# A change to a kernel

A Trainium2 kernel in raw Bass. Each change is traced through the code before it is run; then its result is given, and at the end why.

## The inputs

The reference program's inputs, by name, type and shape:

~~~text
x: float32 [4, 512, 256]
ctx_1024: float32 [4, 512, 256]
g_xattn: float32 [2]
g_ffn: float32 [2]
L0_ffn_gate_w: float32 [32, 256]
L0_ffn_expert_gate: float32 [32, 128, 256]
L0_ffn_expert_up: float32 [32, 128, 256]
L0_ffn_expert_down: float32 [32, 256, 128]
L0_ffn_shared_gate_w: float32 [128, 256]
L0_ffn_shared_up_w: float32 [128, 256]
L0_ffn_shared_down_w: float32 [256, 128]
L1_xattn_w_sim: float32 [768]
L1_xattn_b_sim: float32 [1]
L1_xattn_W_qv: float32 [1024, 256]
L1_xattn_b_qv: float32 [256]
L1_ffn_gate_w: float32 [8, 256]
L1_ffn_gate_bias: float32 [8]
L1_ffn_w1: float32 [8, 256, 256]
L1_ffn_w3: float32 [8, 256, 256]
L1_ffn_w2: float32 [8, 256, 256]
L1_ffn_sw1: float32 [512, 256]
L1_ffn_sw3: float32 [512, 256]
L1_ffn_sw2: float32 [256, 512]
~~~

## The kernel

This version passes the check below. Parts that the changes do not touch are left out, as marked.

~~~python
from contextlib import ExitStack
import concourse.bass as bass
from concourse import mybir
P = 128
BATCH, SEQ, DIM = 4, 512, 256
TOKENS = BATCH * SEQ
TILES = TOKENS // P
TPB = SEQ // P
CH = DIM // P
HEADS, HD = 16, 16
PAIRS = HEADS // 2
BAND = 64
WIN = P + 2 * BAND
# ... lines 14 to 20 left out
FF = 128
WCOLS = 2 * CH * FF + DIM
# ... lines 23 to 40 left out
def gated_xattn_moe_kernel(nc, x_in, kt_in, v_in, ctx_in, ctxt_in, consts_in, gates_in, rw0_in, w0_in,
                           wsim_in, w1row_in, bsim_in, wqv_in, bqv_in, rw1_in, rbias1_in, w1_in, out):
    ctx = ExitStack()
    with ctx:
        def sb(name, shape, dt, scope=ctx):
            return scope.enter_context(nc.sbuf_tensor(name, shape, dt))
        def sem(name):
            return ctx.enter_context(nc.semaphore(name))
        bank = [ctx.enter_context(nc.psum_tensor(f"bank{i}", [P, 512], F32)) for i in range(8)]
        x = sb("x", [P, TILES, DIM], F32)
        consts = sb("consts", [P, P + 2 + TPB * WIN], F32)
        ident = consts[:, 0:P]
        head_mask = consts[:, P:P + 2]
        band_f32 = consts[:, P + 2:P + 2 + TPB * WIN]
        gates = sb("gates", [P, 4], F32)
        tg = sb("tg", [P, 4], F32)
        stats = sb("stats", [P, TILES, 6], F32)
        meanvar = sb("meanvar", [P, TILES, 2], F32)
        varp = sb("varp", [P, TILES], F32)
        minus_half = sb("minus_half", [P, TPB], F32)
        rstd = sb("rstd", [P, TILES], F32)
        a0 = ExitStack()
        kst = sb("kst", [P, PAIRS, KCOLS], F32R, a0)
        kraw = sb("kraw", [P, 2, 896], F32, a0)
        khl0 = sb("khl0", [P, 2, 2, P + WIN], F32R, a0)
        khl1 = sb("khl1", [P, 2, 2, 896], F32R, a0)
        v3 = sb("v3", [P, VTILES, HEADS, VW], BF16, a0)
        vraw = sb("vraw", [P, 2, 5, DIM], F32, a0)
        band = sb("band", [P, TILES, WIN], BF16, a0)
        identb = sb("identb", [P, P], BF16, a0)
        qf = sb("qf", [P, 2, DIM], F32, a0)
        qn = sb("qn", [P, 2, PAIRS, 4, 32], F32R, a0)
        qst = sb("qst", [P, PAIRS, P], F32R, a0)
        qm = sb("qm", [P, 2, 2, PAIRS, P], F32R, a0)
        nmax = sb("nmax", [P, 4, 2], F32, a0)
        prob = sb("prob", [P, 4, 2, WIN], F32, a0)
        pth = sb("pth", [P, 4, 2, WIN], F16, a0)
        ptl = sb("ptl", [P, 4, 2, WIN], F16, a0)
        rden = sb("rden", [P, 2, PAIRS], F32, a0)
        rdeng = sb("rdeng", [P, 2, PAIRS], F32, a0)
        osum = sb("osum", [P, 2, PAIRS, HD], F32, a0)
        a0.close()
        xn = sb("xn", [P, TILES, DIM], F32)
        rt = ExitStack()
        xh = sb("xh", [P, CH, TOKENS], F32R, rt)
        xl = sb("xl", [P, CH, TOKENS], F32R, rt)
        wraw = sb("wraw", [P, 2, WCOLS], F32, rt)
        wh = sb("wh", [P, 2, WCOLS], F32R, rt)
        wl = sb("wl", [P, 2, WCOLS], F32R, rt)
        sil = sb("sil", [P, 2, 512], F32, rt)
        hid = sb("hid", [P, 2, 512], F32, rt)
        hidh = sb("hidh", [P, 2, 512], F32R, rt)
        hidl = sb("hidl", [P, 2, 512], F32R, rt)
        cw = sb("cw", [P, TILES, NB0], F32, rt)
        rraw = sb("rraw", [P, CH, E0], F32, rt)
        rwhl = sb("rwhl", [P, CH, 2 * E0], F32R, rt)
        rbias = sb("rbias", [P, E1], F32, rt)
        lgl = sb("lgl", [P, TILES, E0], F32, rt)
        lg = sb("lg", [P, TILES, E0], F32, rt)
        sc = sb("sc", [P, TILES, E0], F32, rt)
        msc = sb("msc", [P, TILES, E0], F32, rt)
        rep = sb("rep", [P, TILES, E0], F32, rt)
        selw = sb("selw", [P, TILES, E0], F32, rt)
        gs = sb("gs", [P, TILES, 8], F32, rt)
        rank = sb("rank", [P, TILES, 8], F32, rt)
        cmp = sb("cmp", [P, TILES, 8], F32, rt)
        top8 = sb("top8", [P, TILES, 8], F32, rt)
        rsum = sb("rsum", [P, TILES], F32, rt)
        rrec = sb("rrec", [P, TILES], F32, rt)
        rmx = sb("rmx", [P, TILES], F32, rt)
        rt.close()
        a1 = ExitStack()
        craw = sb("craw", [P, CH, SEQ], F32, a1)
        ctxh = sb("ctxh", [P, CH, SEQ], F32R, a1)
        ctxl = sb("ctxl", [P, CH, SEQ], F32R, a1)
        traw = sb("traw", [P, TPB, DIM], F32, a1)
        tokh = sb("tokh", [P, TPB, DIM], F32R, a1)
        tokl = sb("tokl", [P, TPB, DIM], F32R, a1)
        enc = sb("enc", [P, 3, CH, SEQ], F32, a1)
        ench = sb("ench", [P, 3, CH, SEQ], F32R, a1)
        encl = sb("encl", [P, 3, CH, SEQ], F32R, a1)
# ... lines 122 to 128 stand in the diff
        hql = sb("hql", [P, CH, SEQ], F32R, a1)
        prod = sb("prod", [P, CH, SEQ], F32, a1)
        prodh = sb("prodh", [P, CH, SEQ], F32R, a1)
        prodl = sb("prodl", [P, CH, SEQ], F32R, a1)
        wqv = sb("wqv", [P, 4 * CH, DIM], F32, a1)
        wqh = sb("wqh", [P, 3 * CH, DIM], F32R, a1)
        wql = sb("wql", [P, 3 * CH, DIM], F32R, a1)
        w14 = sb("w14", [P, CH, DIM], F32, a1)
        wsim = sb("wsim", [P, 2, CH], F32, a1)
        w1row = sb("w1row", [P, DIM], F32, a1)
        bqv = sb("bqv", [P, DIM], F32, a1)
        bqvg = sb("bqvg", [P, DIM], F32, a1)
        bsim = sb("bsim", [P, 1], F32, a1)
        junk = sb("junk", [P, DIM], F32, a1)
        rterm = sb("rterm", [P, TPB], F32, a1)
        nm1 = sb("nm1", [P, TPB], F32, a1)
        den1 = sb("den1", [P, TPB], F32, a1)
        rd1 = sb("rd1", [P, TPB], F32, a1)
        msim = sb("msim", [P, TPB], F32, a1)
        mx1 = sb("mx1", [P, 1], F32, a1)
        gmx1 = sb("gmx1", [P, 1], F32, a1)
        ngmx1 = sb("ngmx1", [P, 1], F32, a1)
        eb = sb("eb", [P, TPB], F32, a1)
        ebs = sb("ebs", [P, 1], F32, a1)
        ebt = sb("ebt", [P, 1], F32, a1)
        ebr = sb("ebr", [P, 1], F32, a1)
        batt = sb("batt", [P, TPB], F32, a1)
        hbar = sb("hbar", [P, CH], F32, a1)
        a1.close()
        s_const = sem("const_loaded")
        s_bandf = sem("band_loaded")
        s_gates = sem("gates_loaded")
        s_x = [sem(f"x_loaded{b}") for b in range(BATCH)]
        s_kraw = sem("kraw_loaded")
        s_vraw = [sem(f"vraw_loaded{i}") for i in range(2)]
        s_tg = sem("tanh_ready")
        s_band = sem("band_ready")
        s_identb = sem("identb_ready")
        s_ln = [sem(f"ln_stats{i}") for i in range(4)]
        s_lnp = [sem(f"ln_rsqrt{i}") for i in range(4)]
        s_fill = sem("pool_filled")
        s_khi = sem("k_hi")
        s_klo = sem("k_lo")
        s_kst0 = [sem(f"k_stacked0_{g}_") for g in range(4)]
        s_kst = [None] + [sem(f"k_stacked{i}") for i in (1, 2)]
        s_va = sem("v_parts_act")
        s_vd = sem("v_parts_dve")
        s_qn = sem("q_hi")
        s_ql = sem("q_lo")
        s_tq = sem("q_transposed")
        s_qst = sem("q_stacked")
        s_qm = sem("q_masked")
        s_s = sem("scores_ready")
        s_nm = sem("max_ready")
        s_p = sem("probs_ready")
        s_pt = sem("probs_transposed")
        s_pth = sem("pt_hi")
        s_ptl = sem("pt_lo")
        s_pv = sem("pv_done")
        s_rr = sem("rden_ready")
        s_o = sem("o_summed")
        s_os = sem("o_scaled")
        s_xa = sem("x_attended")
        class Moe:
            def __init__(self, n):
                def s(name):
                    return sem(f"{name}{n}")
                self.rload = s("router_loaded")
                self.rhi = s("router_hi")
                self.rlo = s("router_lo")
                self.xn = s("xn_ready")
                self.tr = s("xn_transposed")
                self.xh = s("xh_ready")
                self.xl = s("xl_ready")
# ... lines 203 to 219 left out
        s_a1 = {n: sem("a1_" + n) for n in (
            "par", "bq", "wq", "wqs", "wq2", "ctx_t", "ctx", "chi", "clo", "thi", "tlo", "xn", "tr", "enc", "ehi", "elo",
            "a", "ahi", "alo", "r", "sim", "nm", "p", "rd", "pn", "pt", "pth", "ptl", "msim", "mx", "gmx", "ngmx", "eb", "ebt",
# ... lines 223 to 229 left out
        def s_bank(k, par):
            return bank[TURN_BANKS[(10 * par + S_TURN[k]) % 4]]
        def q_bank(h, par):
            return bank[TURN_BANKS[(10 * par + Q_TURN[h]) % 4]]
# ... lines 234 to 241 left out
        def q_transpose(pe, t, h, par, to):
            pe.wait_ge(s_ql, t + 1)
            for j in range(4):
                src = f32(qn[:, par, 4 * h + j].rearrange("p a b -> p (a b)"))
                mm = pe.transpose(to[:, j * P:(j + 1) * P], src, ident)
            mm.then_inc(s_tq, 1)
        def attention_tensor(pe):
            pe.wait_ge(s_const, 16)
            for h in range(2):
                q_transpose(pe, 0, h, 0, bank[TURN_BANKS[2 + h]])
            def step(t, k, par, last):
                u = 8 * t + k
                if not last:
# ... lines 255 to 268 left out
                    for hh in range(2):
                        ks = kst[:, k, 128 * t:128 * t + WIN] if isinstance(t, int) else kst[:, k, bass.ds(128 * t, WIN)]
                        mm = pe.matmul(sp[:, hh * WIN:(hh + 1) * WIN], qm[:, par, hh, k, :], ks,
                                       start=False, stop=True, skip_group_check=True)
                    mm.then_inc(s_s, 1)
# ... lines 274 to 276 left out
                if late(u, 3) and not (isinstance(u, int) and u - 3 >= UNITS):
# ... lines 278 to 280 left out
                    for hh in range(2):
                        for kb in range(2):
                            mm = pe.transpose(bank[2 + (k + 1) % 2][:, hh * WIN + kb * P:hh * WIN + kb * P + P],
                                              prob[:, (k + 1) % 4, hh, kb * P:(kb + 1) * P], ident)
                    mm.then_inc(s_pt, 1)
                if late(u, 5):
# ... lines 287 to 295 left out
                    for hh in range(2):
                        head = 2 * kk + hh
                        o = bank[6 + kk // 4][:, (head % 8) * VW:(head % 8 + 1) * VW]
                        n = 0
                        for kb in range(2):
# ... lines 301 to 304 left out
                            for part in (pth, ptl):
                                mm = pe.matmul(o, part[:, (k + 3) % 4, hh, kb * P:(kb + 1) * P], vv,
                                               start=(n == 0), stop=(n == 3))
                                n += 1
                    mm.then_inc(s_pv, 1)
# ... lines 310 to 360 left out
        def attention_scalar(act):
            k_hi(0)
            act.wait_ge(s_gates, 16)
            nc.scalar.activation(tg[:, :], gates[:, :], ACT.Tanh).then_inc(s_tg, 1)
            v_act(0, 0)
            q_stack(act, 0, 0, bank[TURN_BANKS[2]])
            q_stack(act, 0, 1, bank[TURN_BANKS[3]])
            k_hi(1)
            def step(t, k, par, last):
                u = 8 * t + k
                if late(u, 3) and not (isinstance(u, int) and u - 3 >= UNITS):
# ... lines 372 to 374 left out
                    nc.scalar.activation(pth[:, (k + 1) % 4], bank[2 + (k + 1) % 2][:, :].rearrange("p (a b) -> p a b", a=2),
# ... lines 376 to 381 left out
                for hh in range(2):
                    e = nc.scalar.activation(prob[:, k % 4, hh, :], s_bank(k, par)[:, hh * WIN:(hh + 1) * WIN], ACT.Exp,
                                             bias=nmax[:, k % 4, hh:hh + 1])
# ... lines 385 to 405 left out
        def attention_vector(dve):
# ... lines 407 to 420 left out
            def o_sum(t, h):
# ... lines 422 to 425 left out
                ov = bank[6 + h][:, 0:8 * VW].rearrange("p (a b) -> p a b", a=8)
# ... lines 427 to 430 left out
                nc.vector.tensor_scalar(rdeng[:, h, :], rden[:, h, :], tg[:, 0:1], None, ALU.mult).then_inc(s_o, 1)
# ... lines 432 to 441 left out
            def step(t, k, par, last):
# ... lines 443 to 457 left out
                if late(u, 4) and not (isinstance(u, int) and u - 4 >= UNITS):
                    dve.wait_ge(s_pth, u - 3)
                    nc.vector.tensor_tensor(ptl[:, k % 4], bank[2 + k % 2][:, :].rearrange("p (a b) -> p a b", a=2),
# ... lines 461 to 558 left out
        def ln_norm(dve, n, b, ready):
            dve.wait_ge(s_lnp[n], 2 * b + 2)
            for t in range(TPB * b, TPB * b + TPB):
                op = nc.vector.tensor_scalar(xn[:, t, :], x[:, t, :], meanvar[:, t, 0:1], rstd[:, t:t + 1],
                                             ALU.subtract, ALU.mult)
            op.then_inc(ready, 1)
        def moe_prep_tensor(pe, L, m):
            ne = (E0, E1)[L]
            def transposes(b):
                pe.wait_ge(m.xn, b + 1)
                if b >= 2:
                    pe.wait_ge(m.xl, 2 * (b - 1))
                for c in range(CH):
                    for j in range(TPB):
                        mm = pe.transpose(bank[2 * (b % 2) + c][:, j * P:(j + 1) * P],
                                          xn[:, TPB * b + j, c * P:(c + 1) * P], ident)
                    mm.then_inc(m.tr, 1)
            def logits(b):
                pe.wait_ge(m.xl, 2 * (b + 1))
                for t in range(TPB * b, TPB * b + TPB):
                    lo = bank[4 + t // 8][:, (t % 8) * 2 * ne:(t % 8 + 1) * 2 * ne]
                    n = 0
                    for c in range(CH):
                        for part in (xh, xl):
                            mm = pe.matmul(lo, part[:, c, t * P:(t + 1) * P], rwhl[:, c, 0:2 * ne],
                                           start=(n == 0), stop=(n == 3))
                            n += 1
                mm.then_inc(m.lg, 1)
# ... lines 587 to 592 left out
        def moe_tensor(pe, L, m, nb):
            def gate_up(v, b, par):
# ... lines 595 to 600 left out
                for half, ready in ((0, m.gate), (1, m.up)):
                    if half == 1 and late(v, 2):
                        pe.wait_ge(m.h, v - 1)
                    o = bank[2 * half + vp]
                    n = 0
                    for c in range(CH):
                        w = slice((CH * half + c) * FF, (CH * half + c + 1) * FF)
                        for wp, xp in ((wh, xh), (wh, xl), (wl, xh)):
                            mm = pe.matmul(o[:, :], wp[:, par, w], xp[:, c, b * SEQ:(b + 1) * SEQ],
                                           start=(n == 0), stop=(n == 5))
                            n += 1
                    mm.then_inc(ready, 1)
            def down(v, b, par):
# ... lines 614 to 619 left out
                for j in range(TPB):
                    o = bank[4 + 2 * vp + j // 2][:, (j % 2) * DIM:(j % 2 + 1) * DIM]
                    n = 0
                    for hp, wp in ((hidh, wh), (hidh, wl), (hidl, wh)):
                        mm = pe.matmul(o, hp[:, vp, j * P:(j + 1) * P], wp[:, par, 2 * CH * FF:WCOLS],
                                       start=(n == 0), stop=(n == 2))
                        n += 1
                mm.then_inc(m.y, 1)
# ... lines 628 to 642 left out
        def moe_scalar(act, L, m, nb):
# ... lines 644 to 648 left out
            def step(v, b):
# ... lines 650 to 653 left out
                nc.scalar.activation(sil[:, vp], bank[vp][:, :], ACT.Silu).then_inc(m.sil, 1)
# ... lines 655 to 672 left out
        def moe_vector(dve, L, m, nb, routing):
            def add(v, e, b):
# ... lines 675 to 678 left out
                for j in range(TPB):
                    t = TPB * b + j
                    w = cw[:, t, e:e + 1] if isinstance(e, int) else cw[:, t, bass.ds(e, 1)]
                    op = nc.vector.scalar_tensor_tensor(
                        out=x[:, t, :], in0=bank[4 + 2 * vp + j // 2][:, (j % 2) * DIM:(j % 2 + 1) * DIM],
                        scalar=w, in1=x[:, t, :], op0=ALU.mult, op1=ALU.add)
                op.then_inc(m.acc, 1)
            def step(v, e, b):
# ... lines 687 to 691 left out
                nc.vector.tensor_tensor(hid[:, vp], sil[:, vp], bank[2 + vp][:, :], ALU.mult).then_inc(m.h, 1)
# ... lines 693 to 732 left out
        def moe_prep_vector(dve, L, m):
            n = 1 + 2 * L
            ne = (E0, E1)[L]
            if L == 0:
                ln_norm(dve, n, 0, m.xn)
# ... lines 738 to 741 left out
            for b in range(BATCH):
                if b + 1 < BATCH and (L == 0 or b + 1 == BATCH - 1):
                    ln_norm(dve, n, b + 1, m.xn)
                for c in range(CH):
                    dve.wait_ge(m.xh, 2 * b + c + 1)
                    cols = slice(b * SEQ, (b + 1) * SEQ)
                    nc.vector.tensor_tensor(xl[:, c, cols], bank[2 * (b % 2) + c][:, :], f32(xh[:, c, cols]),
                                            ALU.subtract).then_inc(m.xl, 1)
        def moe_prep_scalar(act, L, m):
# ... lines 751 to 753 left out
            for b in range(BATCH):
                for c in range(CH):
                    act.wait_ge(m.tr, 2 * b + c + 1)
                    nc.scalar.activation(xh[:, c, b * SEQ:(b + 1) * SEQ], bank[2 * (b % 2) + c][:, :],
                                         ACT.Copy).then_inc(m.xh, 1)
            act.wait_ge(m.lg, BATCH)
            for h in range(2):
                lv = bank[4 + h][:, 0:8 * 2 * ne].rearrange("p (t e) -> p t e", t=8)
# ... lines 762 to 780 left out
        def logits_sum(dve, link, m, ne):
            dve.wait_ge(m.lgl, 1)
            for h in range(2):
                lv = bank[4 + h][:, 0:8 * 2 * ne].rearrange("p (t e) -> p t e", t=8)
# ... lines 785 to 790 left out
        def route0_vector(dve, m):
# ... lines 792 to 795 left out
            link(nc.vector.tensor_scalar(cw[:, :, 0:SH0], cw[:, :, 0:SH0], tg[:, 2:3], None, ALU.mult))
# ... lines 797 to 804 left out
                                             ALU.mult))
                for t in range(TILES):
                    op = nc.vector.max(top8[:, t, :], msc[:, t, :])
                link(op)
            def chosen():
                for t in range(TILES):
                    op = nc.vector.match_replace(out=rep[:, t, :], in_to_replace=top8[:, t, :], in_values=msc[:, t, :],
                                                 imm_value=-1.0)
                link(op)
                link(nc.vector.tensor_tensor(selw[:, :, :], rep[:, :, :], msc[:, :, :], ALU.not_equal))
            def weights():
                link(nc.vector.tensor_tensor(selw[:, :, :], selw[:, :, :], msc[:, :, :], ALU.mult))
                link(nc.vector.tensor_reduce(rsum[:, :], selw[:, :, :], AX_X, ALU.add))
                link(nc.vector.tensor_scalar(rsum[:, :], rsum[:, :], 1e-12, None, ALU.max))
                link(nc.vector.reciprocal(rrec[:, :], rsum[:, :]))
                link(nc.vector.tensor_scalar(rrec[:, :], rrec[:, :], tg[:, 2:3], None, ALU.mult))
                link(nc.vector.tensor_tensor(cw[:, :, SH0:NB0], selw[:, :, :], over_experts(rrec[:, :], E0), ALU.mult))
            return groups, candidates, chosen, weights
        def route0_scalar(act, m):
            act.wait_ge(m.lgl, 2)
            nc.scalar.activation(sc[:, :, :], lg[:, :, :], ACT.Sigmoid).then_inc(m.ra, 1)
        def route1_vector(dve, m):
            link = Chain(dve, m.rs)
            logits_sum(dve, link, m, E1)
            link(nc.vector.tensor_reduce(rmx[:, :], lg[:, :, 0:E1], AX_X, ALU.max))
            link(nc.vector.tensor_tensor(msc[:, :, 0:E1], lg[:, :, 0:E1], over_experts(rmx[:, :], E1), ALU.subtract))
            link(nc.vector.memset(cw[:, :, 0:SH1], 1.0))
            link(nc.vector.tensor_scalar(cw[:, :, 0:SH1], cw[:, :, 0:SH1], tg[:, 3:4], None, ALU.mult))
            def softmax():
                dve.wait_ge(m.ra, 1)
                link(nc.vector.tensor_reduce(rsum[:, :], rep[:, :, 0:E1], AX_X, ALU.add))
                link(nc.vector.reciprocal(rrec[:, :], rsum[:, :]))
                link(nc.vector.tensor_tensor(sc[:, :, 0:E1], rep[:, :, 0:E1], over_experts(rrec[:, :], E1), ALU.mult))
                link(nc.vector.tensor_tensor(gs[:, :, :], sc[:, :, 0:E1],
                                             rbias[:, :].unsqueeze(1).broadcast_to([P, TILES, E1]), ALU.add))
            def order():
                ranks(link, gs)
            def weights():
                link(nc.vector.tensor_scalar(cmp[:, :, :], rank[:, :, :], float(TOP1) - 0.5, None, ALU.is_lt))
                link(nc.vector.tensor_tensor(selw[:, :, 0:E1], cmp[:, :, :], sc[:, :, 0:E1], ALU.mult))
                link(nc.vector.tensor_scalar(selw[:, :, 0:E1], selw[:, :, 0:E1], tg[:, 3:4], None, ALU.mult))
            def spread():
                link(nc.vector.tensor_copy(cw[:, :, SH1:NB1].rearrange("p t (e k) -> p t e k", k=2),
                                           selw[:, :, 0:E1].unsqueeze(3).broadcast_to([P, TILES, E1, 2])))
            return softmax, order, weights, spread
        def route1_scalar(act, m):
            act.wait_ge(m.rs, 2)
            nc.scalar.activation(rep[:, :, 0:E1], msc[:, :, 0:E1], ACT.Exp).then_inc(m.ra, 1)
        A = s_a1
        def sync_a1(sp):
            sp.wait_ge(moe[0].acc, 4 * NB0)
            for b in range(BATCH):
                if b:
                    sp.wait_ge(A["clo"], b)
                sp.dma_start(craw[:, :, :], ctxt_in[:, :, b * SEQ:(b + 1) * SEQ]).then_inc(A["ctx_t"], 16)
                if b:
                    sp.wait_ge(A["tlo"], b)
                sp.dma_start(traw[:, :, :], ctx_in[:, b * TPB:(b + 1) * TPB, :]).then_inc(A["ctx"], 16)
                if b == 0:
                    sp.dma_start(wsim[:, :, :], wsim_in).then_inc(A["par"], 16)
                    sp.dma_start(w1row[:, :], w1row_in.broadcast_to([P, DIM])).then_inc(A["par"], 16)
                    sp.dma_start(bsim[:, :], bsim_in.broadcast_to([P, 1])).then_inc(A["par"], 16)
                    sp.dma_start(bqv[:, :], bqv_in.broadcast_to([P, DIM])).then_inc(A["par"], 16)
                    sp.dma_start(wqv[:, :, :], wqv_in).then_inc(A["wq"], 16)
        def tensor_a1(pe):
            def transposes(b):
                pe.wait_ge(A["xn"], b + 1)
                if b >= 1:
                    pe.wait_ge(A["a"], 2 * b)
                if b >= 2:
                    pe.wait_ge(A["hbc"], b - 1)
                for c in range(CH):
                    for j in range(TPB):
# ... lines 878 to 887 stand in the diff
                    for c in range(CH):
                        for ap_, cp in ((aench, ctxh), (aench, ctxl), (aencl, ctxh)):
                            mm = pe.matmul(bank[j % 2][:, :], ap_[:, c, j * P:(j + 1) * P], cp[:, c, :],
                                           start=(k == 0), stop=(k == 5))
                            k += 1
                    mm.then_inc(A["sim"], 1)
            def probs_transposed(b, chunks):
                pe.wait_ge(A["pn"], 4 * b + 4)
                for jc in chunks:
                    if jc >= 2:
                        pe.wait_ge(A["ptl"], 4 * b + jc - 1)
# ... lines 899 to 905 stand in the diff
                pe.wait_ge(A["batt"], b + 1)
                if b + 1 < BATCH:
                    pe.wait_ge(A["a"], 2 * b + 4)
                for c in range(CH):
                    for j in range(TPB):
                        mm = pe.matmul(bank[2][:, c:c + 1], xn[:, TPB * b + j, c * P:(c + 1) * P], batt[:, j:j + 1],
                                       start=(j == 0), stop=(j == TPB - 1))
                mm.then_inc(A["hb"], 1)
            def attended(b):
                pe.wait_ge(A["tlo"], b + 1)
                if b:
                    pe.wait_ge(A["prod"], 2 * b)
                for c in range(CH):
                    k = 0
                    for jc in range(TPB):
                        if c == 0:
                            pe.wait_ge(A["ptl"], 4 * b + jc + 1)
                        for tp, pp in ((tokh, p1th), (tokh, p1tl), (tokl, p1th)):
                            mm = pe.matmul(bank[6 + c][:, :], tp[:, jc, c * P:(c + 1) * P], pp[:, jc, :],
                                           start=(k == 0), stop=(k == 11))
                            k += 1
                    mm.then_inc(A["hq"], 1)
            def output(b):
                pe.wait_ge(A["elo"], b + 1)
                pe.wait_ge(A["wlo"], b + 1)
                for j0 in (0, 2):
                    for g, (fh, fl) in enumerate(((ench[:, b % 3], encl[:, b % 3]), (hqh, hql), (prodh, prodl))):
# ... lines 933 to 958 stand in the diff
                output(b)
        def scalar_a1(act):
            def encoder(b):
                if b >= 3:
                    act.wait_ge(A["o"], 4 * (b - 2))
                    act.wait_ge(A["prod"], 2 * (b - 2))
                for c in range(CH):
                    act.wait_ge(A["tr"], 2 * b + c + 1)
                    nc.scalar.activation(ench[:, b % 3, c, :], bank[2 + c][:, :], ACT.Copy).then_inc(A["ehi"], 1)
                    nc.scalar.activation(enc[:, b % 3, c, :], bank[2 + c][:, :], ACT.Copy).then_inc(A["enc"], 1)
                if b:
                    act.wait_ge(A["sim"], 4 * b)
                for c in range(CH):
                    act.wait_ge(A["a"], 2 * b + c + 1)
                    nc.scalar.activation(aench[:, c, :], aenc[:, c, :], ACT.Copy).then_inc(A["ahi"], 1)
            def context(b):
                act.wait_ge(A["ctx_t"], 16 * b + 16)
                if b:
                    act.wait_ge(A["sim"], 4 * b)
                nc.scalar.activation(ctxh[:, :, :], craw[:, :, :], ACT.Copy).then_inc(A["chi"], 1)
            def tokens(b):
                act.wait_ge(A["ctx"], 16 * b + 16)
# ... lines 981 to 992 stand in the diff
                nc.scalar.activation(eb[:, :], msim[:, :], ACT.Exp, bias=ngmx1[:, :],
                                     accum_out=ebs[:, :]).then_inc(A["eb"], 1)
            def probs_high(b, chunks):
                if b and 0 in chunks:
                    act.wait_ge(A["hq"], 2 * b)
                for jc in chunks:
                    act.wait_ge(A["pt"], 4 * b + jc + 1)
                    nc.scalar.activation(p1th[:, jc, :], bank[4 + jc % 2][:, :], ACT.Copy).then_inc(A["pth"], 1)
            def weights_high(b):
                act.wait_ge(A["w14"], b + 1)
                if b:
                    act.wait_ge(A["o"], 4 * b)
                nc.scalar.activation(wqh[:, 0:CH, :], w14[:, :, :], ACT.Copy).then_inc(A["whi"], 1)
            def attended_high(b):
                for c in range(CH):
                    act.wait_ge(A["hq"], 2 * b + c + 1)
                    nc.scalar.activation(hqh[:, c, :], bank[6 + c][:, :], ACT.Copy).then_inc(A["hqh"], 1)
            def product_high(b):
                for c in range(CH):
                    act.wait_ge(A["prod"], 2 * b + c + 1)
                    nc.scalar.activation(prodh[:, c, :], prod[:, c, :], ACT.Copy).then_inc(A["prh"], 1)
            context(0)
            encoder(0)
# ... lines 1016 to 1031 stand in the diff
                if b + 1 < BATCH:
                    row_exp(b + 1)
                product_high(b)
                if b + 1 < BATCH:
                    tokens(b + 1)
                if b + 2 < BATCH:
                    encoder(b + 2)
        def vector_a1(dve):
            def row_terms(b):
                if b:
                    dve.wait_ge(A["msim"], b)
                for j in range(TPB):
                    if 4 * b + j:
                        dve.wait_ge(A["r"], 4 * b + j)
                    nc.vector.tensor_tensor_reduce(out=junk[:, :], in0=xn[:, TPB * b + j, :], in1=w1row[:, :], scale=1.0,
                                                   scalar=bsim[:, 0:1], op0=ALU.mult, op1=ALU.add,
                                                   accum_out=rterm[:, j:j + 1]).then_inc(A["r"], 1)
            def encoder(b):
                if b:
                    dve.wait_ge(A["alo"], b)
                for c in range(CH):
                    dve.wait_ge(A["enc"], 2 * b + c + 1)
                    nc.vector.tensor_scalar(aenc[:, c, :], bank[2 + c][:, :], wsim[:, 1, c:c + 1], wsim[:, 0, c:c + 1],
                                            ALU.mult, ALU.add).then_inc(A["a"], 1)
# ... lines 1056 to 1066 stand in the diff
                    dve.wait_ge(A["eb"], b)
                nc.vector.tensor_tensor(msim[:, :], rterm[:, :], nm1[:, :], ALU.subtract).then_inc(A["msim"], 1)
                dve.wait_ge(A["msim"], b + 1)
                nc.vector.tensor_reduce(mx1[:, :], msim[:, :], AX_X, ALU.max).then_inc(A["mx"], 1)
            def normalised(b):
                for j in range(TPB):
# ... lines 1073 to 1079 stand in the diff
            def row_softmax(b):
                dve.wait_ge(A["ebt"], b + 1)
                nc.vector.reciprocal(ebr[:, :], ebt[:, :]).then_inc(A["ebr"], 1)
                dve.wait_ge(A["ebr"], b + 1)
                nc.vector.tensor_scalar(batt[:, :], eb[:, :], ebr[:, 0:1], None, ALU.mult).then_inc(A["batt"], 1)
            def probs_low(b, chunks):
                for jc in chunks:
                    dve.wait_ge(A["pth"], 4 * b + jc + 1)
                    nc.vector.tensor_tensor(p1tl[:, jc, :], bank[4 + jc % 2][:, :], f32(p1th[:, jc, :]),
                                            ALU.subtract).then_inc(A["ptl"], 1)
            def weights_by_bar(b):
                dve.wait_ge(A["hb"], b + 1)
                nc.vector.tensor_copy(hbar[:, :], bank[2][:, 0:CH]).then_inc(A["hbc"], 1)
                dve.wait_ge(A["hbc"], b + 1)
                for c in range(CH):
                    op = nc.vector.scalar_tensor_tensor(out=w14[:, c, :], in0=wqv[:, 3 * CH + c, :], scalar=hbar[:, c:c + 1],
                                                        in1=wqv[:, c, :], op0=ALU.mult, op1=ALU.add)
                op.then_inc(A["w14"], 1)
            def weights_low(b):
                dve.wait_ge(A["whi"], b + 1)
                nc.vector.tensor_tensor(wql[:, 0:CH, :], w14[:, :, :], f32(wqh[:, 0:CH, :]),
                                        ALU.subtract).then_inc(A["wlo"], 1)
            def features(b):
                for c in range(CH):
                    dve.wait_ge(A["hqh"], 2 * b + c + 1)
                    nc.vector.tensor_tensor(prod[:, c, :], enc[:, b % 3, c, :], bank[6 + c][:, :],
                                            ALU.mult).then_inc(A["prod"], 1)
                    nc.vector.tensor_tensor(hql[:, c, :], bank[6 + c][:, :], f32(hqh[:, c, :]),
                                            ALU.subtract).then_inc(A["hql"], 1)
                for c in range(CH):
                    dve.wait_ge(A["prh"], 2 * b + c + 1)
                    nc.vector.tensor_tensor(prodl[:, c, :], prod[:, c, :], f32(prodh[:, c, :]),
# ... lines 1112 to 1121 stand in the diff
            ln_norm(dve, 2, 0, A["xn"])
            dve.wait_ge(A["par"], 64)
            nc.vector.tensor_scalar(bqvg[:, :], bqv[:, :], tg[:, 1:2], None, ALU.mult).then_inc(A["bq"], 1)
            encoder(0)
            dve.wait_ge(A["xn"], 1)
# ... lines 1127 to 1133 stand in the diff
            nc.vector.tensor_tensor(wql[:, CH:3 * CH, :], wqv[:, CH:3 * CH, :], f32(wqh[:, CH:3 * CH, :]),
                                    ALU.subtract).then_inc(A["wq2"], 1)
            row_softmax(0)
            ln_norm(dve, 2, 2, A["xn"])
# ... lines 1138 to 1148 stand in the diff
                features(b)
                if b + 1 < BATCH:
                    row_softmax(b + 1)
                if b + 3 < BATCH:
# ... lines 1153 to 1166 stand in the diff
                nc.gpsimd.tensor_tensor(ctxl[:, :, :], craw[:, :, :], f32(ctxh[:, :, :]), ALU.subtract).then_inc(A["clo"], 1)
            def encoder_low(b):
                pool.wait_ge(A["enc"], 2 * b + 2)
                nc.gpsimd.tensor_tensor(encl[:, b % 3], enc[:, b % 3], f32(ench[:, b % 3]),
                                        ALU.subtract).then_inc(A["elo"], 1)
            def token_low(b):
                pool.wait_ge(A["thi"], b + 1)
                nc.gpsimd.tensor_tensor(tokl[:, :, :], traw[:, :, :], f32(tokh[:, :, :]), ALU.subtract).then_inc(A["tlo"], 1)
            def add_bias(b):
                pool.wait_ge(A["xn"], b + 1)
                for t in range(TPB * b, TPB * b + TPB):
                    nc.gpsimd.tensor_tensor(x[:, t, :], x[:, t, :], bqvg[:, :], ALU.add).then_inc(A["xb"], 1)
            def row_max(b):
                pool.wait_ge(A["mx"], b + 1)
                nc.gpsimd.partition_all_reduce(gmx1[:, :], mx1[:, :], P, RMAX).then_inc(A["gmx"], 1)
            def row_sum(b):
                pool.wait_ge(A["eb"], b + 1)
                nc.gpsimd.partition_all_reduce(ebt[:, :], ebs[:, :], P, RADD).then_inc(A["ebt"], 1)
            ln_rsqrt(pool, 2, 0)
            ln_rsqrt(pool, 2, 1)
            context_low(0)
            encoder_low(0)
            pool.wait_ge(A["bq"], 1)
            add_bias(0)
            ln_rsqrt(pool, 2, 2)
            row_max(0)
            token_low(0)
            row_sum(0)
            context_low(1)
            encoder_low(1)
            add_bias(1)
            for b in range(BATCH):
                if b + 1 < BATCH:
                    row_max(b + 1)
                if b + 3 < BATCH:
                    ln_rsqrt(pool, 2, b + 3)
                if b + 2 < BATCH:
                    context_low(b + 2)
                if b + 1 < BATCH:
                    row_sum(b + 1)
                if b + 2 < BATCH:
                    add_bias(b + 2)
                if b + 1 < BATCH:
                    token_low(b + 1)
                if b + 2 < BATCH:
                    encoder_low(b + 2)
        @block.sync
        def _(sp):
            def load_keys(s):
                if s >= 1:
                    sp.wait_ge(s_klo, s)
                a, b = KPIECES[s]
                sp.dma_start(kraw[:, :, 0:b - a], kt_in[:, :, a:b]).then_inc(s_kraw, 16)
            def load_values(g):
                if g >= 2:
                    sp.wait_ge(s_vd, 2 * g - 2)
                a, b = VGROUPS[g]
                sp.dma_start(vraw[:, g % 2, 0:b - a, :], v_in[:, a:b, :]).then_inc(s_vraw[g % 2], 16)
            def load_x(b):
                sp.dma_start(x[:, b * TPB:(b + 1) * TPB, :], x_in[:, b * TPB:(b + 1) * TPB, :]).then_inc(s_x[b], 16)
            def stack_keys(s):
                sp.wait_ge(s_klo, s + 1)
                a, b = KPIECES[s]
                parts = khl1 if s else khl0
                for g in range(4):
                    for r, part in enumerate((0, 1, 1, 0)):
                        sp.dma_start(kst[32 * r:32 * r + 32, 2 * g:2 * g + 2, a:b].bitcast(F32),
                                     parts[32 * g:32 * g + 32, part].bitcast(F32)).then_inc(s_kst[s] or s_kst0[g], 16)
            load_x(0)
            load_keys(0)
            sp.dma_start(consts[:, 0:P + 2], consts_in[:, 0:P + 2]).then_inc(s_const, 16)
            sp.dma_start(band_f32, consts_in[:, P + 2:]).then_inc(s_bandf, 16)
            load_values(0)
            sp.dma_start(gates[:, :], gates_in.broadcast_to([P, 4])).then_inc(s_gates, 16)
# ... lines 1241 to 1312 left out
def kernel(**inputs):
# ... lines 1314 to 1319 left out
    def by_tile(v):
        return v.reshape(-1, P, DIM).transpose(1, 0, 2)
    def by_chunk(w):
        return w.reshape(-1, P, w.shape[1]).transpose(1, 0, 2)
    tokens = a["ctx_1024"].reshape(TOKENS, DIM)
# ... lines 1325 to 1337 left out
    arrays = {
        "x": by_tile(a["x"]), "kt": kt, "v": by_tile(padded), "ctx": by_tile(tokens), "ctxt": by_chunk(tokens.T),
        "consts": consts, "gates": np.concatenate([a["g_xattn"], a["g_ffn"]])[None],
        "rw0": by_chunk(a["L0_ffn_gate_w"].T), "w0": w0, "wsim": wsim, "w1row": a["L1_xattn_w_sim"][None, 0:DIM],
# ... lines 1342 to 1347 left out
    args.append(nc.dram_tensor("out", (P, TILES, DIM), mb.dt.float32, kind="ExternalOutput").ap())
    gated_xattn_moe_kernel(nc, *args)
    r = run(nc, [arrays], core_ids=[0])
    return np.asarray(r.results[0]["out"]).transpose(1, 0, 2).reshape(BATCH, SEQ, DIM)
~~~

## The check

Each version is built for the chip and then run in the instruction-level simulator with its race detector on. The run must end, and the outputs must be finite and agree with the reference within bounds. A version can fail by a data race, a semaphore race, a deadlock, NaN or inf, wrong values, a read of memory that it has not written, or a refusal by the build. The simulator fills memory that was never written with NaN and refuses most reads of bytes that still belong to an earlier tile.

## Change 1, to the kernel above

~~~diff
--- before.py
+++ after.py
@@ -122,7 +122,7 @@
         aenc = sb("aenc", [P, CH, SEQ], F32, a1)
         aench = sb("aench", [P, CH, SEQ], F32R, a1)
         aencl = sb("aencl", [P, CH, SEQ], F32R, a1)
-        prob1 = sb("prob1", [P, TPB, SEQ], F32, a1)
+        prob1 = sb("prob1", [P, 2, TPB, SEQ], F32, a1)
         p1th = sb("p1th", [P, TPB, SEQ], F32R, a1)
         p1tl = sb("p1tl", [P, TPB, SEQ], F32R, a1)
         hqh = sb("hqh", [P, CH, SEQ], F32R, a1)
@@ -878,10 +878,10 @@
                         mm = pe.transpose(bank[2 + c][:, j * P:(j + 1) * P], xn[:, TPB * b + j, c * P:(c + 1) * P],
                                           ident)
                     mm.then_inc(A["tr"], 1)
-            def scores(b):
+            def scores(b, tiles):
                 pe.wait_ge(A["alo"], b + 1)
                 pe.wait_ge(A["clo"], b + 1)
-                for j in range(TPB):
+                for j in tiles:
                     if 4 * b + j >= 2:
                         pe.wait_ge(A["p"], 4 * b + j - 1)
                     k = 0
@@ -899,7 +899,7 @@
                     elif b:
                         pe.wait_ge(A["x"], 4 * b)
                     for j in range(TPB):
-                        mm = pe.transpose(bank[4 + jc % 2][:, j * P:(j + 1) * P], prob1[:, j, jc * P:(jc + 1) * P],
+                        mm = pe.transpose(bank[4 + jc % 2][:, j * P:(j + 1) * P], prob1[:, b % 2, j, jc * P:(jc + 1) * P],
                                           ident)
                     mm.then_inc(A["pt"], 1)
             def context_bar(b):
@@ -933,26 +933,26 @@
                         if g and j0 == 0:
                             pe.wait_ge(A["hql" if g == 1 else "prl"], 2 * b + 2)
                         for j in (j0, j0 + 1):
-                            if g == 0 and j0:
-                                pe.wait_ge(A["x"], 4 * b + j - 1)
                             k = 0
                             for c in range(CH):
                                 for fp, wp in ((fh, wqh), (fh, wql), (fl, wqh)):
-                                    mm = pe.matmul(bank[4 + j % 2][:, 0:DIM], fp[:, c, j * P:(j + 1) * P],
+                                    mm = pe.matmul(bank[4 + j % 2][:, (j // 2) * DIM:(j // 2 + 1) * DIM], fp[:, c, j * P:(j + 1) * P],
                                                    wp[:, CH * g + c, :], start=(g == 0 and k == 0),
                                                    stop=(g == 2 and k == 5))
                                     k += 1
                             if g == 2:
                                 mm.then_inc(A["o"], 1)
             transposes(0)
-            scores(0)
+            scores(0, range(TPB))
             transposes(1)
             for b in range(BATCH):
                 probs_transposed(b, (0, 1))
+                if b + 1 < BATCH:
+                    scores(b + 1, (0, 1))
                 context_bar(b)
                 probs_transposed(b, (2, 3))
                 if b + 1 < BATCH:
-                    scores(b + 1)
+                    scores(b + 1, (2, 3))
                 if b + 2 < BATCH:
                     transposes(b + 2)
                 attended(b)
@@ -981,12 +981,12 @@
                 if b:
                     act.wait_ge(A["hq"], 2 * b)
                 nc.scalar.activation(tokh[:, :, :], traw[:, :, :], ACT.Copy).then_inc(A["thi"], 1)
-            def softmax(b):
-                if b:
-                    act.wait_ge(A["pt"], 4 * b)
-                for j in range(TPB):
+            def softmax(b, tiles):
+                if b >= 2 and 0 in tiles:
+                    act.wait_ge(A["pt"], 4 * (b - 1))
+                for j in tiles:
                     act.wait_ge(A["nm"], 4 * b + j + 1)
-                    nc.scalar.activation(prob1[:, j, :], bank[j % 2][:, :], ACT.Exp, bias=nm1[:, j:j + 1],
+                    nc.scalar.activation(prob1[:, b % 2, j, :], bank[j % 2][:, :], ACT.Exp, bias=nm1[:, j:j + 1],
                                          accum_out=den1[:, j:j + 1]).then_inc(A["p"], 1)
             def row_exp(b):
                 act.wait_ge(A["ngmx"], b + 1)
@@ -1016,16 +1016,18 @@
             tokens(0)
             act.wait_ge(A["wq"], 16)
             nc.scalar.activation(wqh[:, CH:3 * CH, :], wqv[:, CH:3 * CH, :], ACT.Copy).then_inc(A["wqs"], 1)
-            softmax(0)
+            softmax(0, range(TPB))
             context(1)
             row_exp(0)
             encoder(1)
             for b in range(BATCH):
                 probs_high(b, (0, 1))
+                if b + 1 < BATCH:
+                    softmax(b + 1, (0, 1))
                 weights_high(b)
                 probs_high(b, (2, 3))
                 if b + 1 < BATCH:
-                    softmax(b + 1)
+                    softmax(b + 1, (2, 3))
                 if b + 2 < BATCH:
                     context(b + 2)
                 attended_high(b)
@@ -1056,11 +1058,12 @@
                 dve.wait_ge(A["ahi"], 2 * b + 2)
                 nc.vector.tensor_tensor(aencl[:, :, :], aenc[:, :, :], f32(aench[:, :, :]),
                                         ALU.subtract).then_inc(A["alo"], 1)
-            def maxima(b):
-                for j in range(TPB):
+            def maxima(b, tiles):
+                for j in tiles:
                     dve.wait_ge(A["sim"], 4 * b + j + 1)
                     nc.vector.tensor_reduce(nm1[:, j:j + 1], bank[j % 2][:, :], AX_X, ALU.max,
                                             negate=True).then_inc(A["nm"], 1)
+            def row_maxima(b):
                 dve.wait_ge(A["nm"], 4 * b + 4)
                 dve.wait_ge(A["r"], 4 * b + 4)
                 if b:
@@ -1073,7 +1076,7 @@
                     dve.wait_ge(A["p"], 4 * b + j + 1)
                     nc.vector.reciprocal(rd1[:, j:j + 1], den1[:, j:j + 1]).then_inc(A["rd"], 1)
                     dve.wait_ge(A["rd"], 4 * b + j + 1)
-                    nc.vector.tensor_scalar(prob1[:, j, :], prob1[:, j, :], rd1[:, j:j + 1], None,
+                    nc.vector.tensor_scalar(prob1[:, b % 2, j, :], prob1[:, b % 2, j, :], rd1[:, j:j + 1], None,
                                             ALU.mult).then_inc(A["pn"], 1)
                 dve.wait_ge(A["gmx"], b + 1)
                 nc.vector.tensor_scalar(ngmx1[:, :], gmx1[:, :], -1.0, None, ALU.mult).then_inc(A["ngmx"], 1)
@@ -1112,10 +1115,11 @@
                                             ALU.subtract).then_inc(A["prl"], 1)
             def residual(b):
                 dve.wait_ge(A["xb"], TPB * (b + 1))
-                for j in range(TPB):
+                for j in (0, 2, 1, 3):
                     t = TPB * b + j
-                    dve.wait_ge(A["o"], t + 1)
-                    nc.vector.scalar_tensor_tensor(out=x[:, t, :], in0=bank[4 + j % 2][:, 0:DIM], scalar=tg[:, 1:2],
+                    if j < 2:
+                        dve.wait_ge(A["o"], t + 3)
+                    nc.vector.scalar_tensor_tensor(out=x[:, t, :], in0=bank[4 + j % 2][:, (j // 2) * DIM:(j // 2 + 1) * DIM], scalar=tg[:, 1:2],
                                                    in1=x[:, t, :], op0=ALU.mult, op1=ALU.add).then_inc(A["x"], 1)
             ln_stats(dve, 2, 0)
             ln_stats(dve, 2, 1)
@@ -1127,7 +1131,8 @@
             row_terms(0)
             ln_norm(dve, 2, 1, A["xn"])
             ln_stats(dve, 2, 2)
-            maxima(0)
+            maxima(0, range(TPB))
+            row_maxima(0)
             normalised(0)
             encoder(1)
             dve.wait_ge(A["wqs"], 1)
@@ -1138,11 +1143,14 @@
             row_terms(1)
             for b in range(BATCH):
                 probs_low(b, (0, 1))
+                if b + 1 < BATCH:
+                    maxima(b + 1, (0, 1))
                 weights_by_bar(b)
                 probs_low(b, (2, 3))
                 weights_low(b)
                 if b + 1 < BATCH:
-                    maxima(b + 1)
+                    maxima(b + 1, (2, 3))
+                    row_maxima(b + 1)
                     normalised(b + 1)
                 if b + 3 < BATCH:
                     ln_stats(dve, 2, b + 3)
@@ -1153,14 +1161,15 @@
                     ln_norm(dve, 2, b + 3, A["xn"])
                 if b + 2 < BATCH:
                     encoder(b + 2)
-                    dve.wait_ge(A["xn"], b + 3)
-                    row_terms(b + 2)
                 if b == BATCH - 1:
                     for other in range(b):
                         ln_stats(dve, 3, other)
                     for other in range(b):
                         ln_norm(dve, 3, other, moe[1].xn)
                 residual(b)
+                if b + 2 < BATCH:
+                    dve.wait_ge(A["xn"], b + 3)
+                    row_terms(b + 2)
         def pool_a1(pool):
             def context_low(b):
                 pool.wait_ge(A["chi"], b + 1)
~~~

### Trace

1. Hunks in order.
- H1: `prob1` becomes [P, 2, TPB, SEQ] F32, from 8 KiB to 16 KiB per partition.
- H2: `scores(b, tiles)`; banks 0/1, semaphores alo, clo, p, sim.
- H3: the transposes read `prob1[:, b % 2]`; banks 4/5.
- H4: `output` drops the wait on `A["x"]`; tile j goes to column half j // 2 of bank 4 + j % 2. The PE order splits `scores(b + 1)`.
- H5: `softmax(b, tiles)`; the pt wait becomes 4(b − 1) for b ≥ 2.
- H6: the ACT order splits `softmax(b + 1)` round `weights_high`.
- H7: `maxima` is split from the new `row_maxima`; nm1, msim.
- H8: `normalised` uses slot b % 2.
- H9: `residual` runs in order 0, 2, 1, 3 with waits o ≥ t + 3.
- H10, H11: DVE order with split `maxima`.
- H12: `row_terms(b + 2)` moves after `residual(b)`.

2. SBUF space. The a1 scope per partition, in bytes: craw, ctxh, ctxl, traw, tokh, tokl 6 × 4096 = 24576; enc, ench, encl 3 × 12288 = 36864; aenc trio 12288; prob1 16384; p1th, p1tl 16384; hqh, hql, prod, prodh, prodl 20480; wqv 8192; wqh, wql 12288; w14 2048; w1row, bqv, bqvg, junk 4096; small tiles about 200. Sum 153800. Outside the scope: x 16384, xn 16384, consts (130 + 1024) × 4 = 4616, stats and the rest about 700. Total about 191900, against about 208 KiB = 212992 usable by the Trainium skill, page "SBUF — State Buffer". The margin is some 20 KiB.

3. Accumulation in `output`. With j0 = 0, tiles 0 and 1 run groups g = 0..2 in banks 4 and 5, columns 0:256. With j0 = 2, tiles 2 and 3 start in columns 256:512 of the same banks. Does the second start damage the first half? The Trainium skill, page "PSUM — Partial Sum Buffer", states that a first matmul clears the written-bits of the bank and not the data, and warns only of two groups open at once. Tile 0's group stops at g == 2, k == 5 before j0 = 2 begins, so one group is open per bank and the finished sum stays readable.

4. Bank conflict between `output` and `residual`. o increments in order j = 0, 1, 2, 3, reaching 4b + 1 to 4b + 4. `residual` j = 0 waits for t + 3 = 4b + 3: tile 2 is done, the last PE write to bank 4. j = 2 follows behind that wait on the same queue. j = 1 waits for 4b + 4: tile 3 done, bank 5 final. For b = 0 the values are 3 and 4; for b = 3, 15 and 16, the full count. While DVE reads bank 4, `output` can only be writing bank 5. The removed x wait guarded reuse of columns 0:256, which no longer happens. The next writer, `probs_transposed(b + 1)`, waits for `A["x"] >= 4(b + 1)`, all four reads. Before `output`, `attended(b)` has waited for ptl up to 4b + 4, so the earlier reads of banks 4/5 are finished.

5. prob1 slots. Writer `softmax(b)`, in-place `normalised(b)`, reader `probs_transposed(b)` behind pn ≥ 4b + 4. Slot 0 serves b = 0, 2; slot 1 serves b = 1, 3. `softmax(2, (0, 1))` waits for pt ≥ 4, all transposes of batch 0; `softmax(3, ...)` waits for pt ≥ 8. Tiles (2, 3) follow on the same queue. Slot 1 is first written by `softmax(1)` before any read, and each slot is fully written, 4 × 512 columns.

6. den1 and nm1, single-buffered. `softmax(1, (0, 1))` writes `den1[:, 0:2]` without the old pt wait. Are the reciprocals of batch 0 done? ACT ran `probs_high(0, (0, 1))` just before, waiting for pt ≥ 1; that transpose waited for pn ≥ 4, and each pn followed a wait on rd. The chain holds for every b. `maxima(1, (0, 1))` overwrites `nm1[:, 0:2]`. Its readers: ACT's exp of batch 0, covered by DVE's wait p ≥ 4 in `normalised(0)`, and the msim subtraction, followed by `dve.wait_ge(A["msim"], b + 1)` in `row_maxima(0)`. Both precede the overwrite with a semaphore. rd1 keeps one read per write behind pn, and the sim wait of the next batch follows PE's pn wait.

7. Banks 0/1. `scores(1, (0, 1))`: j = 0 waits for p ≥ 3 (tile 2 of batch 0 left bank 0), j = 1 for p ≥ 4. Tiles 2, 3 wait for p ≥ 5, 6. p follows nm, so DVE's read is over too. sim, nm and p still count in tile order.

8. Deadlock, first trip. PE: transposes of chunks 0, 1 (pt 2), then `scores(1, (0, 1))` needs alo ≥ 2 and clo ≥ 2. alo 2 comes from DVE's prologue `encoder(1)`, fed by ACT's prologue `encoder(1)`; clo 2 from Pool's `context_low(1)` after prologue `context(1)`. Pool first passes `row_sum(0)`, which needs only `row_exp(0)`. DVE: `probs_low` (ptl 2), `maxima(1, (0, 1))` needs sim 5, 6, supplied. ACT's softmax gives p 5, 6. `context_bar(0)` needs batt 1 from the prologue; then hb, w14, whi, chunks 2, 3, wlo, `scores(1, (2, 3))`, and `row_maxima(1)` with r ≥ 8 from prologue `row_terms(1)`. All resolve.

9. Middle trip, b = 1. `scores(2, (0, 1))` needs alo ≥ 3 from DVE `encoder(2)` in trip 0, which precedes `residual(0)`. It waits for ACT `encoder(2)` at the end of ACT's trip 0, needing tr 5, 6, sim ≥ 8 and, earlier, prod 2; PE issues `transposes(2)` and `attended(0)` before `output(0)`. clo 3: `context_low(2)` needs `context(2)` (sim ≥ 8) and ctx_t 48, whose DMA waits for clo ≥ 2, with the earlier traw load waiting for tlo ≥ 1. `output(0)` needs prl 2 from `features(0)`, ahead of `encoder(2)`. No cycle. In trip 3 no split calls occur.

10. Moved `row_terms(b + 2)`. It reads xn, which `residual` does not write, waits for xn ≥ b + 3 and msim ≥ b + 2 (given in `row_maxima(b + 1)`), and precedes `row_maxima(b + 2)`. The layer-3 `ln_norm` overwrites xn only from b = 3 on, after `row_terms(3)` in trip 1. Its neighbour, the last `residual` op, shares no buffer with it.

11. `ln_stats` is left out and is untouched.

12. Weighing. Space fits, operands keep their engines and memories, every count matches, and no cycle was found. The riskiest new access is `residual` reading bank 4 or 5 while `output` fills the second half; `dve.wait_ge(A["o"], t + 3)` closes it. Next is the den1 overwrite, ordered through pt and pn. The version is expected to pass.

Verdict before the run: it passes the check (chance of passing: 85 in 100).

### Result

The version passed the check.

## Why change 1 passed

A near version failed with a data race:

~~~text
PsumBankConflict: PSUM bank conflict (core 0): DVE READ(bank4) and the earlier PE WRITE(bank4) both use PSUM bank 4, partitions 0-31, and nothing orders them: the earlier instruction is PE instruction #5498 and engine DVE is only synchronized with PE instructions through #5462.
Prior Instruction I-3390 :  PE Matmult out=[dt.float32@bank4_set+256:[[512, 128], [1, 256]]] in=[dt.float32r@wqh_set+1280:[[1536, 128], [1, 256]], dt.float32r@prodl_set+768:[[1024, 128], [1, 128]]] start_tensor_calc=False stop_tensor_calc=True tile_size=(128, 128) tile_position=(0, 0)  update:S[a1_o]++1
[cut]
~~~

From that version to this one:

~~~diff
--- before.py
+++ after.py
@@ -1116,7 +1116,8 @@
             def residual(b):
                 dve.wait_ge(A["xb"], TPB * (b + 1))
-                for j in range(TPB):
+                for j in (0, 2, 1, 3):
                     t = TPB * b + j
-                    dve.wait_ge(A["o"], t + 1)
+                    if j < 2:
+                        dve.wait_ge(A["o"], t + 3)
                     nc.vector.scalar_tensor_tensor(out=x[:, t, :], in0=bank[4 + j % 2][:, (j // 2) * DIM:(j // 2 + 1) * DIM], scalar=tg[:, 1:2],
                                                    in1=x[:, t, :], op0=ALU.mult, op1=ALU.add).then_inc(A["x"], 1)
~~~

The exposed place is banks 4 and 5 in `output` and `residual`. The change drops PE's wait on `A["x"]` and sends tiles 2 and 3 to columns 256:512 of the banks that hold tiles 0 and 1. The Trainium skill, page "PSUM — Partial Sum Buffer", gives the rule: two engines in one bank and quadrant collide even on different addresses, so the guard goes by bank.

In the near version, `dve.wait_ge(A["o"], t + 1)` lets the j = 0 read of bank 4 start at o = 4b + 1, while tile 2 is still accumulating there. The message shows this: the PE matmul writes `bank4_set+256`, reads `prodl`, has `stop_tensor_calc=True` and increments `a1_o`, so it is tile 2's last matmul. DVE is ordered only through #5462; the 36 instructions from there to #5498 match the matmuls from tile 0's last one to tile 2's last one: 6 of tile 1's third group, 12 and 12 of tiles 2 and 3 in their first two groups, and 6 of tile 2's third group (6 + 12 + 12 + 6). The DVE read is likely `residual` at j = 0.

`dve.wait_ge(A["o"], t + 3)` waits for 4b + 3 at j = 0 (bank 4 final) and 4b + 4 at j = 1 (bank 5 final); the order (0, 2, 1, 3) puts each second half behind its bank's wait. The chip was not run.

The trace in hindsight. Step 4 decided it: the waits recount to 3 and 4 for b = 0, 15 and 16 for b = 3, and step 12 named this access as the riskiest, which the near version's conflict confirms. The pass settles the space (step 2) and, in the simulator only, the den1 overwrite ordered through pt and pn (step 6) and the absence of a cycle (steps 8 and 9). Steps 8 and 9 passed over `ln_stats` and `ln_rsqrt`, whose bodies are left out; step 11 named only the first.

To carry over. When a change packs two matmul outputs into column halves of one PSUM bank and removes the writer's wait, check that every read of either half waits for the count of the last matmul into that bank, not only for the reader's own tile.
